# Start-up of the language-model tower kernel: regrouped weight loads, with the folded gate constant computed during the first pipeline steps

A Trainium2 kernel in raw Bass, reviewed for correctness before it was run.

## The reference

~~~python
import numpy as np
import jax
import jax.numpy as jnp
def _softmax(x, axis=-1):
    return jax.nn.softmax(x, axis=axis)
def _gelu(x):
    return jax.nn.gelu(x, approximate=True)
def _silu(x):
    return jax.nn.silu(x)
def _sigmoid(x):
    return jax.nn.sigmoid(x)
def _layernorm(x, axis=-1, eps=1e-05):
    m = jnp.mean(x, axis=axis, keepdims=True)
    v = jnp.var(x, axis=axis, keepdims=True)
    return (x - m) / jnp.sqrt(v + eps)
def _scatter_add(tgt, idx, src, axis=0):
    return tgt.at[idx].add(src)
def _segment_sum(src, seg, n):
    return jax.ops.segment_sum(src, seg, n)
kernel_name = 'mk_lm_tower_d1_tok_ids256_r4_c7116a'
def setup_inputs(seed: int=0):
    np.random.seed(seed)
    _w = jnp.asarray
    def _rec_inputs():
        import jax
        import jax.numpy as jnp
        _rk = jax.random.key(seed)
        x = jax.random.randint(jax.random.fold_in(_rk, 1), (64, 128), 0, 1024, jnp.int32)
        return x
    x = _rec_inputs()
    def _L0_tok_setup():
        import jax, jax.numpy as jnp
        import numpy as np
        SEQ_LEN = 1024
        EMB = 64
        BATCH = 4
        def _naive_softmax(s):
            e = jnp.exp(s)
            return e / jnp.sum(e, axis=-1, keepdims=True)
        key = jax.random.key(seed)
        k_x, k_e, k_q, k_k, k_v = jax.random.split(key, 5)
        scale = 0.02
        x = jax.random.randint(k_x, (BATCH, SEQ_LEN), 0, SEQ_LEN)
        emb_table = jax.random.normal(k_e, (SEQ_LEN, EMB), dtype=jnp.float32)
        Wq = jax.random.normal(k_q, (EMB, EMB), dtype=jnp.float32) * scale
        Wk = jax.random.normal(k_k, (EMB, EMB), dtype=jnp.float32) * scale
        Wv = jax.random.normal(k_v, (EMB, EMB), dtype=jnp.float32) * scale
        bq = jnp.zeros((EMB,), dtype=jnp.float32)
        bk = jnp.zeros((EMB,), dtype=jnp.float32)
        bv = jnp.zeros((EMB,), dtype=jnp.float32)
        return {'x': x, 'emb_table': emb_table, 'Wq': Wq, 'bq': bq, 'Wk': Wk, 'bk': bk, 'Wv': Wv, 'bv': bv}
    _L0_tok_all = _L0_tok_setup()
    _L0_tok_in = {k: v for k, v in _L0_tok_all.items() if k in ('emb_table', 'Wq', 'bq', 'Wk', 'bk', 'Wv', 'bv')}
    del _L0_tok_all
    def _L0_attn_setup():
        import math
        import jax, jax.numpy as jnp
        import numpy as np
        EPS_DIV = 1e-07
        EPS_NORM = 1e-12
        def _l2_normalize(x, axis):
            n = jnp.sqrt(jnp.sum(x * x, axis=axis, keepdims=True))
            return x / jnp.maximum(n, EPS_NORM)
        key = jax.random.key(seed)
        ks = jax.random.split(key, 5)
        b, N, C = (8, 1024, 64)
        x = jax.random.normal(ks[0], (b, N, C), dtype=jnp.float32)
        W_qkv = jax.random.normal(ks[1], (C, 3 * C), dtype=jnp.float32) * (1.0 / math.sqrt(C))
        b_qkv = jax.random.normal(ks[2], (3 * C,), dtype=jnp.float32) * 0.02
        W_out = jax.random.normal(ks[3], (C, C), dtype=jnp.float32) * (1.0 / math.sqrt(C))
        b_out = jax.random.normal(ks[4], (C,), dtype=jnp.float32) * 0.02
        return {'x': x, 'W_qkv': W_qkv, 'b_qkv': b_qkv, 'W_out': W_out, 'b_out': b_out}
    _L0_attn_all = _L0_attn_setup()
    _L0_attn_in = {k: v for k, v in _L0_attn_all.items() if k in ('W_qkv', 'b_qkv', 'W_out', 'b_out')}
    del _L0_attn_all
    def _L0_ffn_setup():
        import jax, jax.numpy as jnp
        import numpy as np
        B, S, H, F, E, K = (8, 1024, 64, 128, 16, 2)
        EPS = 1e-05
        key = jax.random.key(seed)
        ks = jax.random.split(key, 9)
        sc = 0.02
        return {'x': jax.random.normal(ks[0], (B, S, H), dtype=jnp.float32), 'gate_w': jax.random.normal(ks[1], (H, E), dtype=jnp.float32) * sc, 'gate_b': jnp.zeros((E,), dtype=jnp.float32), 'w1': jax.random.normal(ks[2], (E, H, F), dtype=jnp.float32) * sc, 'b1': jnp.zeros((E, F), dtype=jnp.float32), 'w2': jax.random.normal(ks[3], (E, F, H), dtype=jnp.float32) * sc, 'b2': jnp.zeros((E, H), dtype=jnp.float32), 'gamma': jnp.ones((H,), dtype=jnp.float32), 'beta': jnp.zeros((H,), dtype=jnp.float32)}
    _L0_ffn_all = _L0_ffn_setup()
    _L0_ffn_in = {k: v for k, v in _L0_ffn_all.items() if k in ('gate_w', 'gate_b', 'w1', 'b1', 'w2', 'b2', 'gamma', 'beta')}
    del _L0_ffn_all
    return {'x': x, 'L0_tok_emb_table': _L0_tok_in['emb_table'], 'L0_tok_Wq': _L0_tok_in['Wq'], 'L0_tok_bq': _L0_tok_in['bq'], 'L0_tok_Wk': _L0_tok_in['Wk'], 'L0_tok_bk': _L0_tok_in['bk'], 'L0_tok_Wv': _L0_tok_in['Wv'], 'L0_tok_bv': _L0_tok_in['bv'], 'L0_attn_W_qkv': _L0_attn_in['W_qkv'], 'L0_attn_b_qkv': _L0_attn_in['b_qkv'], 'L0_attn_W_out': _L0_attn_in['W_out'], 'L0_attn_b_out': _L0_attn_in['b_out'], 'L0_ffn_gate_w': _L0_ffn_in['gate_w'], 'L0_ffn_gate_b': _L0_ffn_in['gate_b'], 'L0_ffn_w1': _L0_ffn_in['w1'], 'L0_ffn_b1': _L0_ffn_in['b1'], 'L0_ffn_w2': _L0_ffn_in['w2'], 'L0_ffn_b2': _L0_ffn_in['b2'], 'L0_ffn_gamma': _L0_ffn_in['gamma'], 'L0_ffn_beta': _L0_ffn_in['beta']}
def reference(x, L0_tok_emb_table, L0_tok_Wq, L0_tok_bq, L0_tok_Wk, L0_tok_bk, L0_tok_Wv, L0_tok_bv, L0_attn_W_qkv, L0_attn_b_qkv, L0_attn_W_out, L0_attn_b_out, L0_ffn_gate_w, L0_ffn_gate_b, L0_ffn_w1, L0_ffn_b1, L0_ffn_w2, L0_ffn_b2, L0_ffn_gamma, L0_ffn_beta):
    import jax
    import jax.numpy as jnp
    def _L0_tok_ref(x, emb_table, Wq, bq, Wk, bk, Wv, bv):
        import jax, jax.numpy as jnp
        import numpy as np
        SEQ_LEN = 1024
        EMB = 64
        BATCH = 4
        def _naive_softmax(s):
            e = jnp.exp(s)
            return e / jnp.sum(e, axis=-1, keepdims=True)
        emb = emb_table[x]
        q = emb @ Wq + bq
        k = emb @ Wk + bk
        v = emb @ Wv + bv
        inv = 1.0 / jnp.sqrt(jnp.float32(EMB))
        score = jnp.einsum('bse,bte->bst', q, k) * inv
        attn = _naive_softmax(score)
        return jnp.einsum('bst,bte->bse', attn, v)
    def _L0_attn_ref(x, W_qkv, b_qkv, W_out, b_out):
        import math
        import jax, jax.numpy as jnp
        import numpy as np
        EPS_DIV = 1e-07
        EPS_NORM = 1e-12
        def _l2_normalize(x, axis):
            n = jnp.sqrt(jnp.sum(x * x, axis=axis, keepdims=True))
            return x / jnp.maximum(n, EPS_NORM)
        b, N, C = x.shape
        qkv = x @ W_qkv + b_qkv
        q, k, v = jnp.split(qkv, 3, axis=2)
        q = q - jnp.mean(q, axis=2, keepdims=True)
        k = k - jnp.mean(k, axis=2, keepdims=True)
        q2 = q * q
        k2 = k * k
        q2s = jnp.sum(q2, axis=2, keepdims=True)
        k2s = jnp.sum(k2, axis=2, keepdims=True)
        k2 = _l2_normalize(k2 / (k2s + EPS_DIV), axis=-2)
        q2 = _l2_normalize(q2 / (q2s + EPS_DIV), axis=-1)
        kv = jnp.einsum('bnc,bnd->bcd', k2, v)
        t2 = jnp.einsum('bnc,bcd->bnd', q2, kv) / math.sqrt(N)
        attn = v + t2
        return attn @ W_out + b_out
    def _L0_ffn_ref(x, gate_w, gate_b, w1, b1, w2, b2, gamma, beta):
        import jax, jax.numpy as jnp
        import numpy as np
        B, S, H, F, E, K = (8, 1024, 64, 128, 16, 2)
        EPS = 1e-05
        gate_logits = x @ gate_w + gate_b
        topk_vals, topk_idx = jax.lax.top_k(gate_logits, K)
        topk_w = jax.nn.softmax(topk_vals, axis=-1)
        h = jax.nn.relu(jnp.einsum('bsh,ehf->bsef', x, w1) + b1)
        expert_out = jnp.einsum('bsef,efh->bseh', h, w2) + b2
        sel = jnp.take_along_axis(expert_out, topk_idx[:, :, :, None], axis=2)
        moe = jnp.sum(topk_w[..., None] * sel, axis=2)
        y = x + moe
        mu = jnp.mean(y, axis=-1, keepdims=True)
        var = jnp.var(y, axis=-1, keepdims=True)
        return (y - mu) / jnp.sqrt(var + EPS) * gamma + beta
    h = _L0_tok_ref(x, L0_tok_emb_table, L0_tok_Wq, L0_tok_bq, L0_tok_Wk, L0_tok_bk, L0_tok_Wv, L0_tok_bv)
    h = h + _L0_attn_ref(_layernorm(h, axis=-1), L0_attn_W_qkv, L0_attn_b_qkv, L0_attn_W_out, L0_attn_b_out)
    h = h + _L0_ffn_ref(_layernorm(h, axis=-1), L0_ffn_gate_w, L0_ffn_gate_b, L0_ffn_w1, L0_ffn_b1, L0_ffn_w2, L0_ffn_b2, L0_ffn_gamma, L0_ffn_beta)
    return h
_drawn_inputs = setup_inputs
def setup_inputs(seed=0):
    import zlib
    import numpy as np
    out = dict(_drawn_inputs(seed))
    spreads = {'L0_tok_bq': (0.0, 0.8),
     'L0_tok_bk': (0.0, 0.8),
     'L0_tok_bv': (0.0, 0.1),
     'L0_ffn_gate_b': (0.0, 0.786),
     'L0_ffn_b1': (0.0, 0.8),
     'L0_ffn_b2': (0.0, 0.8),
     'L0_ffn_gamma': (1.0, 0.2),
     'L0_ffn_beta': (0.0, 0.516)}
    factors = {'L0_tok_Wq': 8.0,
     'L0_tok_Wk': 8.0,
     'L0_attn_b_qkv': 2.976,
     'L0_attn_b_out': 8.0,
     'L0_ffn_gate_w': 5.505,
     'L0_ffn_w1': 8.0,
     'L0_ffn_w2': 8.0}
    for name, (base, spread) in spreads.items():
        noise = np.random.default_rng([zlib.crc32(name.encode()), seed]).standard_normal(out[name].shape)
        drawn = base * np.exp(spread * noise) if base else spread * noise
        out[name] = jnp.asarray(drawn.astype(out[name].dtype))
    for name, factor in factors.items():
        out[name] = (out[name] * factor).astype(out[name].dtype)
    return out
~~~

## The kernel before

This version passed the check below.

Parts that the change does not touch are left out, as marked.

~~~python
from contextlib import ExitStack
import concourse.bass as bass
from concourse import mybir
F32 = mybir.dt.float32
F32R = mybir.dt.float32r
I32 = mybir.dt.int32
U32 = mybir.dt.uint32
ACT = mybir.ActivationFunctionType
ALU = mybir.AluOpType
AX = mybir.AxisListType
P = 128
CHUNK = 4
PAIRS = CHUNK // 2
SLOTS = 8
Z_BANKS = 3
RING = 4
PARTS = 4
LN_EPS = 1e-5
SUM_EPS = 1e-7
NORM_EPS = 1e-12
class Chunk:
    def __init__(self, number, half, parity):
        self.number, self.half, self.parity = number, half, parity
    def at(self, per_chunk, n):
        return self.number * per_chunk + n
    def before(self, per_chunk, n=None):
        if isinstance(self.number, int) and self.number == 0:
            return None
        return (self.number - 1) * per_chunk + (per_chunk if n is None else n)
class Step:
    def __init__(self, k, chunks, m=None):
        def chunk(off):
            n = k + off
            if m is not None:
                return Chunk(2 * m + n, m + n // 2, n % 2)
            return Chunk(n, n // 2, n % 2) if 0 <= n < chunks else None
        self.old, self.moe, self.gate, self.linear, self.attend, self.fetch = (chunk(o) for o in range(-1, 5))
        self.at = {"old": self.old, "moe": self.moe, "gate": self.gate, "linear": self.linear,
                   "attend": self.attend, "fetch": self.fetch}
def steps(engine, chunks, body):
    first, last = 2, (chunks - 4) // 2 * 2
    for k in range(-4, first):
        body(Step(k, chunks))
    with engine.Fori(first // 2, last // 2) as m:
# ... lines 45 to 48 left out
def wait(engine, semaphore, value):
    if value is not None:
        engine.wait_ge(semaphore, value)
def build(nc, x, emb, Wq, bq, Wk, bk, Wv, bv, W_qkv, b_qkv, W_out, b_out,
          gate_w, gate_b, w1, b1, w2, b2, gamma, beta, out):
    SEQS, T = x.shape
    VOCAB, C = emb.shape
    E, _, F = w1.shape
    CHUNKS = SEQS // CHUNK
    TOK = CHUNK * T
    VT = VOCAB // P
    GW = 200
    assert T == P and F == P and C == 64 and E == 2 * SLOTS and CHUNKS % 2 == 0
    SCORE_SCALE = float(C) ** -0.5
    KV_SCALE = float(T) ** -0.5
    SMALL = 16 * 12
    N_CONST = 13
    gates_dram = [nc.dram_tensor(f"gates{i}", (E, TOK), F32, kind="Internal").ap() for i in range(2)]
    table = nc.dram_tensor("qkv_table", (VOCAB, 3 * C), F32, kind="Internal").ap()
    with ExitStack() as ctx:
        def sb(name, shape, dt=F32):
            return ctx.enter_context(nc.sbuf_tensor(name, shape, dt))
        def ps(name):
            return ctx.enter_context(nc.psum_tensor(name, [P, 512], F32))
        def sem(name):
            return ctx.enter_context(nc.semaphore(name))
        bank_a, bank_b, bank_c, bank_d, bank_acc = (ps(n) for n in ("bank_a", "bank_b", "bank_c", "bank_d", "bank_acc"))
        bank_z = [ps(f"bank_z{i}") for i in range(Z_BANKS)]
        table_banks = [bank_b, bank_c, bank_z[1], bank_z[2]]
        ident = sb("ident", [P, P])
        ident2 = sb("ident2", [P, C])
# ... lines 80 to 84 left out
        tok_w = sb("tok_w", [C + 1, 3 * C])
        qkv_w = sb("qkv_w", [C + 1, 3 * C])
        wout = sb("wout", [C, C])
        wv_t = sb("wv_t", [C, C + 1])
        qk_mean = sb("qk_mean", [C + 1, 2])
        gate_s = sb("gate_s", [P, E])
        gate_parts = sb("gate_parts", [P, 2 * E], F32R)
        gate_bias = sb("gate_bias", [P, E])
        w1_raw = sb("w1_raw", [P, E * F])
        w1_hi = sb("w1_hi", [P, E * F], F32R)
        w1_lo = sb("w1_lo", [P, E * F], F32R)
        w2_s = sb("w2_s", [P, E, C])
        b1_s = sb("b1_s", [E, F])
        b1_neg = sb("b1_neg", [P, E])
        b1_diag = sb("b1_diag", [P, E, E])
        b2_s = sb("b2_s", [E, C])
        gate_const = sb("gate_const", [E, C])
        out_bias = sb("out_bias", [P, C])
        gamma_s = sb("gamma_s", [P, C])
        beta_s = sb("beta_s", [P, C])
        emb_s = sb("emb_s", [P, VT, C])
        emb_t = sb("emb_t", [C + 1, VOCAB])
# ... lines 107 to 156 left out
        yn = sb("yn", [P, CHUNK, C])
        yg = sb("yg", [P, CHUNK, C])
        res = sb("res", [P, CHUNK, C])
        stats = [sb(f"stats{i}", [P, CHUNK, 6]) for i in range(3)]
        mv = [sb(f"mv{i}", [P, CHUNK, 2]) for i in range(3)]
        var = [sb(f"var{i}", [P, CHUNK]) for i in range(3)]
        neg_mean = [sb(f"neg_mean{i}", [P, CHUNK]) for i in range(3)]
        rstd = [sb(f"rstd{i}", [P, CHUNK]) for i in range(3)]
        shift = [sb(f"shift{i}", [P, CHUNK]) for i in range(3)]
        x_in = sem("x_in")
        emb_in = sem("emb_in")
        tokw_in = sem("tokw_in")
        small_in = sem("small_in")
        w1_in = sem("w1_in")
        const_set = sem("const_set")
        x_f_set = sem("x_f_set")
        x_turned = sem("x_turned")
        tok_set = sem("tok_set")
        emb_turned = sem("emb_turned")
        emb_t_set = sem("emb_t_set")
        table_mm = sem("table_mm")
        table_ev = sem("table_ev")
        table_out = sem("table_out")
        centred = sem("centred")
        split = sem("split")
        b_turned = sem("b_turned")
        b1_set = sem("b1_set")
        fused = sem("fused")
        fused_set = sem("fused_set")
        qk_turned = sem("qk_turned")
        scored = sem("scored")
        pv_done = sem("pv_done")
        x1_turned = sem("x1_turned")
        qkv_done = sem("qkv_done")
        kv_done = sem("kv_done")
        q_turned = sem("q_turned")
        t2_done = sem("t2_done")
        x3_turned = sem("x3_turned")
        logits_done = sem("logits_done")
        gates_turned = sem("gates_turned")
# ... lines 197 to 237 left out
        stored = sem("stored")
        N_Q, N_K, N_LN, N_GATE = 4, 2, 4, 7 + 2 * CHUNK
        def fixed(engine):
            engine.nop(nofuse=True)
        block = ctx.enter_context(nc.Block())
        @block.sync
        def _(sp):
            sp.dma_start(emb_s[:], emb.rearrange("(t p) c -> p t c", p=P)).then_inc(emb_in, 16)
            sp.dma_start(x_s[:], x).then_inc(x_in, 16)
            for i, (w, b) in enumerate(((Wq, bq), (Wk, bk), (Wv, bv))):
                sp.dma_start(tok_w[0:C, i * C:(i + 1) * C], w).then_inc(tokw_in, 16)
                sp.dma_start(tok_w[C:C + 1, i * C:(i + 1) * C], b.rearrange("(a c) -> a c", a=1)).then_inc(tokw_in, 16)
            sp.dma_start(qkv_w[0:C, :], W_qkv).then_inc(small_in, 16)
            sp.dma_start(qkv_w[C:C + 1, :], b_qkv.rearrange("(a c) -> a c", a=1)).then_inc(small_in, 16)
            sp.dma_start(wout[:], W_out).then_inc(small_in, 16)
            sp.dma_start(out_bias[:], b_out.partition_broadcast(P)).then_inc(small_in, 16)
            sp.dma_start(b1_s[:], b1).then_inc(small_in, 16)
            sp.dma_start(b2_s[:], b2).then_inc(small_in, 16)
            sp.dma_start(w2_s[:], w2.rearrange("e f c -> f e c")).then_inc(small_in, 16)
            for half in range(2):
                sp.dma_start(gate_s[half * C:(half + 1) * C, :], gate_w).then_inc(small_in, 16)
                sp.dma_start(w1_raw[half * C:(half + 1) * C, :].rearrange("c (e f) -> c e f", e=E),
                             w1.rearrange("e c f -> c e f")).then_inc(w1_in, 16)
            sp.dma_start(gate_bias[:], gate_b.partition_broadcast(P)).then_inc(small_in, 16)
            sp.dma_start(gamma_s[:], gamma.partition_broadcast(P)).then_inc(small_in, 16)
            sp.dma_start(beta_s[:], beta.partition_broadcast(P)).then_inc(small_in, 16)
            for t in range(0, VT, 2):
                sp.wait_ge(table_ev, t + 2)
                sp.dma_start(table[t * P:(t + 2) * P, :].rearrange("(t p) c -> p t c", p=P), table_s[:, t:t + 2, :])\
                  .then_inc(table_out, 16)
            def body(st):
                if st.gate:
                    c = st.gate
                    sp.wait_ge(gates_copied, c.at(1, 1))
                    fixed(sp)
                    if not (isinstance(c.number, int) and c.number < 2):
                        sp.wait_ge(hidden_ready, (c.number - 1) * E)
                    sp.dma_start(gates_dram[c.parity], gates_t[c.parity][:]).then_inc(gates_out[c.parity], 16)
                    sp.wait_ge(gates_out[c.parity], 16 * (c.half + 1))
                    n = E // PARTS
                    for i in range(PARTS):
                        rows = gates_dram[c.parity][i * n:(i + 1) * n, :].rearrange("e t -> (e t)")
                        sp.dma_start(spread[c.parity][:, i * n * TOK:(i + 1) * n * TOK], rows.partition_broadcast(P))\
                          .then_inc(spread_in[c.parity][i], 16)
                if st.old:
                    c = st.old
                    sp.wait_ge(res_done, c.at(1, 1))
                    fixed(sp)
                    rows = out[bass.ds(c.number * CHUNK, CHUNK), :, :].rearrange("s t c -> t s c")
                    sp.dma_start(rows, res[:]).then_inc(stored, 16)
            steps(sp, CHUNKS, body)
            sp.wait_ge(stored, 16 * CHUNKS)
        @block.gpsimd
        def _(pool):
# ... lines 292 to 304 left out
            nc.gpsimd.memset(ones[:], 1.0).then_inc(const_set, 1)
            nc.gpsimd.memset(b1_diag[:], 0.0).then_inc(const_set, 1)
            nc.gpsimd.memset(x1[:, :, C:C + 1], 1.0).then_inc(const_set, 1)
            nc.gpsimd.memset(gath[0][:, :, 3 * C:3 * C + 1], 1.0).then_inc(const_set, 1)
# ... lines 309 to 311 left out
            def gather(c, first, last):
                if first == 0:
                    if not (isinstance(c.number, int) and c.number < 2):
                        pool.wait_ge(pv_done, c.number - 1)
                        pool.wait_ge(gathered[c.parity], 16 * CHUNK * c.half)
                    nc.gpsimd.tensor_copy(rows_now[c.parity][:], tok_id[:, bass.ds(c.number * CHUNK, CHUNK)])\
                      .then_inc(rows_set, 1)
                    pool.wait_ge(rows_set, c.at(1, 1))
                    fixed(pool)
                for s in range(first, last):
                    nc.gpsimd.indirect_dma_start(
                        gath[c.parity][:, s, 0:3 * C], None, table,
                        bass.IndirectOffsetOnAxis(ap=rows_now[c.parity][:, s:s + 1], axis=0),
                    ).then_inc(gathered[c.parity], 16)
            def ln_factors(i, c):
                pool.wait_ge(ln_stat[i], c.at(2 * CHUNK, 2 * CHUNK))
                fixed(pool)
                nc.gpsimd.tensor_scalar(var[i][:], mv[i][:, :, 1], LN_EPS, None, ALU.add).then_inc(ln_pool[i], 1)
                nc.gpsimd.tensor_scalar(neg_mean[i][:], mv[i][:, :, 0], -1.0, None, ALU.mult).then_inc(ln_pool[i], 1)
                pool.wait_ge(ln_pool[i], c.at(N_LN, 1))
                nc.gpsimd.tensor_tensor(rstd[i][:], var[i][:], minus_half[:], ALU.pow).then_inc(ln_pool[i], 1)
# ... lines 333 to 339 left out
            def q_factors(c):
                pool.wait_ge(q4_done, c.at(CHUNK, CHUNK))
                fixed(pool)
                nc.gpsimd.tensor_scalar(q4_max[:], q4_sum[:], NORM_EPS ** 2, None, ALU.max).then_inc(q_pool, 1)
                pool.wait_ge(q_pool, c.at(3, 1))
                nc.gpsimd.tensor_tensor(q_rn[:], q4_max[:], minus_half[:], ALU.pow).then_inc(q_pool, 1)
                pool.wait_ge(q_pool, c.at(3, 2))
                wait(pool, q2n_done, c.before(CHUNK))
                nc.gpsimd.tensor_tensor(q_scale[:], q_rn[:], sq_rec[:, 0:CHUNK], ALU.mult).then_inc(q_pool, 1)
            def k_factors(c):
                pool.wait_ge(k_step, c.at(N_K, 1))
                nc.gpsimd.tensor_tensor(k_rn[:], k_max[:], minus_half[:, 0:PAIRS], ALU.pow).then_inc(k_pool, 1)
            def add_out_bias(c):
                if isinstance(c.number, int) and c.number == 0:
                    pool.wait_ge(small_in, SMALL)
                pool.wait_ge(h1_step, c.at(2, 2))
                if not (isinstance(c.number, int) and c.number < 2):
                    pool.wait_ge(h2_done, 2 * (c.number - 1))
                nc.gpsimd.tensor_tensor(h1b[c.parity][:], h1[:], out_bias[:].unsqueeze(1).to_broadcast([P, CHUNK, C]),
                                        ALU.add).then_inc(h1b_done, 1)
            def add_beta(c):
                pool.wait_ge(h2_done, c.at(2, 2))
                if not (isinstance(c.number, int) and c.number < 2):
                    pool.wait_ge(res_done, c.number - 1)
                nc.gpsimd.tensor_tensor(h2b[c.parity][:], h2[c.parity][:],
                                        beta_s[:].unsqueeze(1).to_broadcast([P, CHUNK, C]),
                                        ALU.add).then_inc(h2b_done, 1)
            def make_gates(c):
                pool.wait_ge(gate_step, c.at(N_GATE, N_GATE))
# ... lines 369 to 371 left out
                wait(pool, gates_turned, c.before(1))
                nc.gpsimd.tensor_tensor(gates[:], weighed[:, :, 0, :], weighed[:, :, 1, :], ALU.add)\
                  .then_inc(pool_gate, 1)
            def result(c):
                pool.wait_ge(yn_done, c.at(CHUNK, CHUNK))
                nc.gpsimd.tensor_tensor(yg[:], yn[:], gamma_s[:].unsqueeze(1).to_broadcast([P, CHUNK, C]),
                                        ALU.mult).then_inc(yg_done, 1)
                pool.wait_ge(yg_done, c.at(1, 1))
                wait(pool, stored, c.before(16))
                nc.gpsimd.tensor_tensor(res[:], yg[:], h2b[c.parity][:], ALU.add).then_inc(res_done, 1)
            def body(st):
                if st.gate:
                    low_parts(st.gate)
                if st.fetch:
                    gather(st.fetch, 0, 3)
# ... lines 387 to 394 left out
                if st.fetch:
                    gather(st.fetch, 3, 4)
                if st.gate:
                    make_gates(st.gate)
                if st.attend:
# ... lines 400 to 408 left out
        def _(act):
# ... lines 410 to 474 left out
            def copy_x3(c):
                act.wait_ge(x3_turned, c.at(1, 1))
                if not (isinstance(c.number, int) and c.number < 2):
                    act.wait_ge(hidden_used, (c.number - 1) * E)
                nc.scalar.copy(x3_t[c.parity][:], bank_d[:]).then_inc(x3_copied, 1)
            def exp_gap(c):
                act.wait_ge(gate_step, c.at(N_GATE, 3 + 2 * CHUNK))
                nc.scalar.activation(gap_exp[:], gap[:], ACT.Exp).then_inc(gap_done, 1)
            def copy_gates(c):
                act.wait_ge(gates_turned, c.at(1, 1))
                if not (isinstance(c.number, int) and c.number < 2):
                    act.wait_ge(gates_out[c.parity], 16 * c.half)
                    act.wait_ge(hidden_used, (c.number - 1) * E)
                nc.scalar.copy(gates_t[c.parity][:], bank_a[0:E, :]).then_inc(gates_copied, 1)
            def norm_y(c):
                wait(act, yg_done, c.before(1))
                normalise(2, c, yn, y, yn_done)
            plan = [(copy_acc, "old"), (copy_x3, "gate"), (exp_scores, "attend"),
                    (fourth_q, "linear"), (fourth_k, "linear"), (norm_q, "linear"), (exp_gap, "gate"),
                    (copy_q, "linear"), (copy_gates, "gate"), (norm_h1, "attend"),
                    (copy_x1, "attend"), (norm_y, "old"), (square_qk, "attend"),
                    (copy_qk, "fetch"), (norm_h2, "linear")]
# ... lines 497 to 500 left out
            steps(act, CHUNKS, body)
        @block.vector
        def _(dve):
            dve.wait_ge(x_in, 16)
            nc.vector.tensor_copy(x_f[:], x_s[:]).then_inc(x_f_set, 1)
            nc.vector.memset(emb_t[C:C + 1, :], 1.0).then_inc(emb_t_set, 1)
            dve.wait_ge(x_turned, 1)
            nc.vector.tensor_copy(tok_id[:], bank_d[:, 0:SEQS]).then_inc(tok_set, 1)
            for half in range(2):
                dve.wait_ge(emb_turned, 1 + half)
                nc.vector.tensor_copy(emb_t[0:C, half * 512:(half + 1) * 512],
                                      (bank_a if half == 0 else bank_acc)[0:C, :]).then_inc(emb_t_set, 1)
            dve.wait_ge(small_in, SMALL)
            nc.vector.tensor_reduce(qk_mean[:], qkv_w[:, 0:2 * C].rearrange("p (a c) -> p a c", a=2), AX.X, ALU.add)\
              .then_inc(centred, 1)
            dve.wait_ge(centred, 1)
            nc.vector.tensor_scalar(qk_mean[:], qk_mean[:], 1.0 / C, None, ALU.mult).then_inc(centred, 1)
            dve.wait_ge(centred, 2)
            for i in range(2):
                nc.vector.tensor_scalar(qkv_w[:, i * C:(i + 1) * C], qkv_w[:, i * C:(i + 1) * C],
                                        qk_mean[:, i:i + 1], None, ALU.subtract).then_inc(centred, 1)
            dve.wait_ge(b_turned, 1)
            nc.vector.tensor_copy(wv_t[:], bank_z[0][0:C, 0:C + 1]).then_inc(b1_set, 1)
            nc.vector.tensor_scalar(b1_neg[:], bank_z[0][:, 128:128 + E], -1.0, None, ALU.mult).then_inc(b1_set, 1)
            dve.wait_ge(const_set, N_CONST)
            nc.vector.tensor_copy(b1_diag[:].rearrange("p a b -> p (a b)")[:, 0:E * E:E + 1],
                                  bank_z[0][:, 128:128 + E]).then_inc(b1_set, 1)
            dve.wait_ge(fused, 1)
            nc.vector.tensor_copy(qkv_w[:, 2 * C:3 * C], bank_z[1][0:C + 1, 0:C]).then_inc(fused_set, 1)
            dve.wait_ge(fused, 2)
            nc.vector.tensor_tensor(gate_const[:], bank_z[2][0:E, 0:C], b2_s[:], ALU.add).then_inc(fused_set, 1)
            nc.vector.tensor_copy(ident2_r[:], ident2[:]).then_inc(split, 1)
            nc.vector.tensor_copy(gate_parts[:, 0:E], gate_s[:]).then_inc(split, 1)
            dve.wait_ge(split, 2)
            nc.vector.tensor_tensor(gate_parts[:, E:2 * E], gate_s[:], gate_parts[:, 0:E].bitcast(F32), ALU.subtract)\
              .then_inc(split, 1)
            dve.wait_ge(w1_in, 32)
            nc.vector.tensor_copy(w1_hi[:], w1_raw[:]).then_inc(split, 1)
            dve.wait_ge(split, 4)
            nc.vector.tensor_tensor(w1_lo[:], w1_raw[:], w1_hi[:].bitcast(F32), ALU.subtract).then_inc(split, 1)
            def ln_stats(i, c, src):
                for s in range(CHUNK):
                    nc.vector.bn_stats(stats[i][:, s, :], src[:, s, :]).then_inc(ln_stat[i], 1)
            def ln_means(i, c):
                dve.wait_ge(ln_stat[i], c.at(2 * CHUNK, CHUNK))
# ... lines 546 to 549 left out
            def expert(c, e):
                dve.wait_ge(z_ready, c.at(E, e + 1))
                if e % (E // PARTS) == 0:
                    dve.wait_ge(spread_in[c.parity][e // (E // PARTS)], 16 * (c.half + 1))
                if e >= RING or c.before(E) is not None:
                    dve.wait_ge(hidden_used, c.at(E, e - RING + 1))
                nc.vector.scalar_tensor_tensor(hidden[e % RING][:], bank_z[e % Z_BANKS][:], b1_neg[:, e:e + 1],
                                               spread[c.parity][:, e * TOK:(e + 1) * TOK],
                                               ALU.max, ALU.mult).then_inc(hidden_ready, 1)
# ... lines 559 to 574 left out
            def sum_squares(c):
                dve.wait_ge(squared, c.at(2, 2))
                nc.vector.tensor_reduce(sq_sum[:].rearrange("p (a s) -> p s a", a=2),
                                        sq[:].rearrange("p s (a c) -> p s a c", a=2), AX.X, ALU.add).then_inc(q_step, 1)
            def invert_sums(c):
                dve.wait_ge(q_step, c.at(N_Q, 1))
                nc.vector.tensor_scalar(sq_sum[:], sq_sum[:], SUM_EPS, None, ALU.add).then_inc(q_step, 1)
                dve.wait_ge(q_step, c.at(N_Q, 2))
                wait(dve, q_pool, c.before(3))
# ... lines 584 to 601 left out
            def residual(c):
                dve.wait_ge(t2_done, c.at(1, 1))
                dve.wait_ge(h1b_done, c.at(1, 1))
                if not (isinstance(c.number, int) and c.number < 2):
                    dve.wait_ge(h2b_done, c.number - 1)
                for half, bank in ((0, bank_b), (1, bank_c)):
                    v_part = bank[:, 0:2 * 3 * C].rearrange("p (s n) -> p s n", s=2)[:, :, 2 * C:3 * C]
# ... lines 609 to 637 left out
            def choose(c):
# ... lines 639 to 643 left out
                dve.wait_ge(gap_done, c.at(1, 1))
                nc.vector.tensor_scalar(gap_sum[:], gap_exp[:], 1.0, None, ALU.add).then_inc(gate_step, 1)
                dve.wait_ge(gate_step, c.at(N_GATE, 5 + 2 * CHUNK))
                nc.vector.reciprocal(top_w[:, :, 0], gap_sum[:]).then_inc(gate_step, 1)
# ... lines 648 to 650 left out
            def add_halves(c):
                dve.wait_ge(acc_turned, c.at(1, 1))
                wait(dve, yn_done, c.before(CHUNK))
                nc.vector.tensor_reduce(y[:], bank_a[:].rearrange("p (s a c) -> p s c a", s=CHUNK, a=2), AX.X, ALU.add)\
                  .then_inc(y_done, 1)
            def y_stats(c):
# ... lines 657 to 660 left out
            plan = [
# ... lines 662 to 664 left out
                [(scale_k, "linear")],
                [(add_gate_bias, "gate"), (prob_sums, "attend"), (add_parts, "gate")],
                [(attended, "attend"), (largest, "gate"), (k_norms, "linear")],
                [(places, "gate")],
                [(norm_kv, "linear"), (h1_stats, "attend"), (choose, "gate")],
                [(second_weight, "gate"), (h1_means, "attend"), (add_halves, "old")],
                [(y_stats, "old")],
                [(y_means, "old")],
                [(residual, "linear")],
                [(h2_stats, "linear")],
                [(h2_means, "linear")],
                [],
                [],
            ]
            def body(st):
                for e in range(E):
                    if st.moe:
                        expert(st.moe, e)
                    for what, stage in plan[e]:
                        if st.at[stage]:
                            what(st.at[stage])
            steps(dve, CHUNKS, body)
        @block.tensor
        def _(pe):
            pe.wait_ge(const_set, N_CONST)
            pe.wait_ge(x_f_set, 1)
            pe.transpose(bank_d[:, 0:SEQS], x_f[:], ident[0:SEQS, 0:SEQS]).then_inc(x_turned, 1)
            pe.wait_ge(emb_in, 16)
            for t in range(VT):
                bank = bank_a if t < VT // 2 else bank_acc
                ins = pe.transpose(bank[0:C, t % (VT // 2) * P:(t % (VT // 2) + 1) * P], emb_s[:, t, :], ident[:])
                if t % (VT // 2) == VT // 2 - 1:
                    ins.then_inc(emb_turned, 1)
            pe.wait_ge(tokw_in, 6 * 16)
            for t in range(VT):
                pe.wait_ge(emb_t_set, 2 + t // (VT // 2))
                if t >= 4:
                    pe.wait_ge(table_ev, t - 3)
                pe.matmul(table_banks[t % 4][:, 0:3 * C], emb_t[:, t * P:(t + 1) * P], tok_w[:],
                          start=True, stop=True).then_inc(table_mm, 1)
            pe.wait_ge(small_in, SMALL)
            pe.wait_ge(table_ev, VT)
            pe.transpose(bank_z[0][0:C, 0:C + 1], qkv_w[:, 2 * C:3 * C], ident[0:C + 1, 0:C + 1])
            pe.transpose(bank_z[0][:, 128:128 + E], b1_s[:], ident[0:E, 0:E]).then_inc(b_turned, 1)
            pe.wait_ge(b1_set, 3)
            pe.matmul(bank_z[1][0:C + 1, 0:C], wv_t[:], wout[:], start=True, stop=True).then_inc(fused, 1)
            for e in range(E):
                ins = pe.matmul(bank_z[2][0:E, 0:C], b1_diag[:, e, :], w2_s[:, e, :], start=(e == 0), stop=(e == E - 1))
            ins.then_inc(fused, 1)
            pe.wait_ge(fused_set, 2)
            pe.wait_ge(centred, 4)
            def half_of(s):
                return s // PAIRS, s % PAIRS
            order = [0, 2, 1, 3]
            def turn_qk(st):
                c = st.fetch
                if st.attend:
                    pe.wait_ge(x1_copied, st.attend.at(1, 1))
                pe.wait_ge(gathered[c.parity], 64 * (c.half + 1))
                for s in range(CHUNK):
                    ins = pe.transpose(bank_a[:, s * P:(s + 1) * P], gath[c.parity][:, s, 0:2 * C], ident[:])
                ins.then_inc(qk_turned, 1)
            def scores(c):
                pe.wait_ge(qk_copied, c.at(2, 2))
                for s in range(CHUNK):
                    cols = slice(s * P, (s + 1) * P)
                    ins = pe.matmul(bank_a[:, cols], qk_t[:, 1, cols], qk_t[:, 0, cols], start=True, stop=True)
                ins.then_inc(scored, 1)
            def p_v(c):
                pe.wait_ge(exp_done, c.at(1, 1))
                for s in range(CHUNK):
                    ins = pe.matmul(bank_a[:, s * (C + 1):(s + 1) * (C + 1)], probs[:, s, :],
                                    gath[c.parity][:, s, 2 * C:3 * C + 1], start=True, stop=True)
                ins.then_inc(pv_done, 1)
            def turn_acc(st):
                pe.wait_ge(acc_copied, st.old.at(1, 1))
                if st.attend:
                    pe.wait_ge(h1_step, st.attend.at(2, 2))
                for s in range(CHUNK):
                    ins = pe.transpose(bank_a[:, s * P:(s + 1) * P], acc[:, s * P:(s + 1) * P], ident[:])
                ins.then_inc(acc_turned, 1)
            def turn_gates(st):
                pe.wait_ge(pool_gate, st.gate.at(2, 2))
                if st.old:
                    pe.wait_ge(y_done, st.old.at(1, 1))
                elif st.attend:
                    pe.wait_ge(h1_step, st.attend.at(2, 2))
                for s in range(CHUNK):
                    ins = pe.transpose(bank_a[0:E, s * P:(s + 1) * P], gates[:, s, :], ident[:])
                ins.then_inc(gates_turned, 1)
            def turn_x1(st):
                pe.wait_ge(x1_done, st.attend.at(CHUNK, CHUNK))
                if st.gate:
                    pe.wait_ge(gates_copied, st.gate.at(1, 1))
                for s in range(CHUNK):
                    ins = pe.transpose(bank_a[0:C + 1, s * P:(s + 1) * P], x1[:, s, :], ident[:])
                ins.then_inc(x1_turned, 1)
            def q_k_v(st):
                pe.wait_ge(x1_copied, st.attend.at(1, 1))
                if st.linear:
                    pe.wait_ge(h2_done, st.linear.at(2, 2))
                for s in range(CHUNK):
                    half, pair = half_of(s)
                    ins = pe.matmul((bank_b, bank_c)[half][:, pair * 3 * C:(pair + 1) * 3 * C],
                                    x1_t[:, s * P:(s + 1) * P], qkv_w[:], start=(pair == 0), stop=(pair == PAIRS - 1),
                                    skip_group_check=True)
                ins.then_inc(qkv_done, 1)
            def turn_x3(c):
                pe.wait_ge(x3_low, c.at(1, 1))
                for s in range(CHUNK):
                    ins = pe.transpose(bank_d[:, s * P:(s + 1) * P],
                                       x3_parts[:, s, :, :].rearrange("p a c -> p (a c)"), ident[:])
                ins.then_inc(x3_turned, 1)
            def gate_logits(c):
                pe.wait_ge(x3_copied, c.at(1, 1))
                for s in range(CHUNK):
                    ins = pe.matmul(bank_d[:, s * 2 * E:(s + 1) * 2 * E], x3_t[c.parity][:, s * P:(s + 1) * P],
                                    gate_parts[:], start=True, stop=True)
                ins.then_inc(logits_done, 1)
            def k_v(st):
                c = st.linear
                pe.wait_ge(v_copied, c.at(2, 2))
                pe.wait_ge(k4_done, c.at(1, 1))
                if st.gate:
                    pe.wait_ge(gate_step, st.gate.at(N_GATE, 2))
                for s in order:
                    half, pair = half_of(s)
                    rows = slice(half * C, (half + 1) * C)
                    pe.matmul(bank_d[rows, pair * C:(pair + 1) * C], k2[:, s, :], v[:, s, :], start=True, stop=True)
                    ins = pe.matmul(bank_d[rows, PAIRS * C + pair:PAIRS * C + pair + 1], k4[:, s, :], ones[:],
                                    start=True, stop=True)
                ins.then_inc(kv_done, 1)
            def turn_q(c):
                pe.wait_ge(q2n_done, c.at(CHUNK, CHUNK))
                pe.wait_ge(k_step, c.at(N_K, N_K))
                for pair in range(PAIRS):
                    ins = pe.transpose(bank_d[:, pair * P:(pair + 1) * P],
                                       q2n[:, pair, :, :].rearrange("p h c -> p (h c)"), ident[:])
                ins.then_inc(q_turned, 1)
            def add_t2(c):
                pe.wait_ge(q_copied, c.at(1, 1))
                for s in order:
                    half, pair = half_of(s)
                    rows = slice(half * C, (half + 1) * C)
                    at = pair * 3 * C + 2 * C
                    ins = pe.matmul((bank_b, bank_c)[half][:, at:at + C], q2n_t[rows, pair, :], kv[rows, pair, :],
                                    start=False, stop=True, skip_group_check=True)
                ins.then_inc(t2_done, 1)
            def hidden_mm(c, e):
                if e >= Z_BANKS:
                    pe.wait_ge(hidden_ready, c.at(E, e - Z_BANKS + 1))
                elif c.before(E) is not None:
                    last = max(n for n in range(E) if n % Z_BANKS == e % Z_BANKS)
                    pe.wait_ge(hidden_ready, c.before(E, last + 1))
                for i, w in enumerate((w1_hi, w1_lo)):
                    ins = pe.matmul(bank_z[e % Z_BANKS][:], w[:, e * F:(e + 1) * F], x3_t[c.parity][:],
                                    start=(i == 0), stop=(i == 1))
                ins.then_inc(z_ready, 1)
            def out_mm(c, j):
                if j == 0:
                    wait(pe, acc_copied, c.before(1))
                    pe.wait_ge(gates_copied, c.at(1, 1))
                    for half in range(2):
                        cols = slice(half * TOK // 2, (half + 1) * TOK // 2)
                        pe.matmul(bank_acc[half * C:(half + 1) * C, cols], gate_const[:], gates_t[c.parity][:, cols],
                                  start=True, stop=False, skip_group_check=True)
                    pe.matmul(bank_acc[0:C, :], ident2_r[:], x3_t[c.parity][:], start=False, stop=False,
                              skip_group_check=True)
                for e in (2 * j, 2 * j + 1):
                    half = e % 2
                    pe.wait_ge(hidden_ready, c.at(E, e + 1))
                    pe.matmul(bank_acc[half * C:(half + 1) * C, :], w2_s[:, e, :], hidden[e % RING][:],
                              start=False, stop=(e >= E - 2), skip_group_check=True).then_inc(hidden_used, 1)
            def of(stage, what):
                return stage, lambda st: what(st.at[stage])
            plan = [
                ([], [of("attend", scores)]),
                ([of("gate", turn_x3)], [of("gate", gate_logits)]),
                ([of("attend", p_v)], [("linear", k_v)]),
                ([], [("old", turn_acc)]),
                ([of("linear", turn_q)], []),
                ([of("linear", add_t2), ("gate", turn_gates)], []),
                ([], [("attend", turn_x1)]),
                ([("attend", q_k_v)], [("fetch", turn_qk)]),
            ]
            def body(st):
                if st.gate and isinstance(st.gate.number, int) and st.gate.number == 0:
                    pe.wait_ge(split, 5)
                for j in range(SLOTS):
                    if st.moe:
                        hidden_mm(st.moe, 2 * j)
                        hidden_mm(st.moe, 2 * j + 1)
                    for n in range(2):
                        if n == 1 and st.moe and j > 0:
                            out_mm(st.moe, j - 1)
                        for stage, what in plan[j][n]:
                            if st.at[stage]:
                                what(st)
                if st.moe:
                    out_mm(st.moe, SLOTS - 1)
            steps(pe, CHUNKS, body)
_INS = ["x", "L0_tok_emb_table", "L0_tok_Wq", "L0_tok_bq", "L0_tok_Wk", "L0_tok_bk", "L0_tok_Wv", "L0_tok_bv",
        "L0_attn_W_qkv", "L0_attn_b_qkv", "L0_attn_W_out", "L0_attn_b_out", "L0_ffn_gate_w", "L0_ffn_gate_b",
        "L0_ffn_w1", "L0_ffn_b1", "L0_ffn_w2", "L0_ffn_b2", "L0_ffn_gamma", "L0_ffn_beta"]
def kernel(**inputs):
# ... lines 870 to 875 left out
    for name in _INS:
        a = np.ascontiguousarray(inputs[name])
        arrays[f"in_{name}"] = a
        args.append(nc.dram_tensor(f"in_{name}", a.shape, _mybir.dt.from_np(a.dtype), kind="ExternalInput").ap())
    shape = (*inputs["x"].shape, inputs["L0_tok_emb_table"].shape[1])
    args.append(nc.dram_tensor("out_0", shape, _mybir.dt.float32, kind="ExternalOutput").ap())
# ... lines 882 to 885 left out
~~~

## The change

The single semaphore that covered twelve start-up loads is split by consumer into `attn_in`, `gate_in`, `w2_in` and `bias_in`. The attention weights are loaded first, and the expert, gate and bias loads are queued behind the stores of the qkv table. The matmuls and add that build `gate_const` leave the preamble and run in the unrolled steps k = -3 and k = -2, when the `bank_z` banks are otherwise idle. The first gathers and attention steps can then begin before the large expert weights have arrived.

~~~diff
--- before.py
+++ after.py
@@ -28,8 +28,9 @@
             return None
         return (self.number - 1) * per_chunk + (per_chunk if n is None else n)
 class Step:
     def __init__(self, k, chunks, m=None):
+        self.k = k if m is None else None
         def chunk(off):
             n = k + off
             if m is not None:
                 return Chunk(2 * m + n, m + n // 2, n % 2)
@@ -60,9 +61,8 @@
     GW = 200
     assert T == P and F == P and C == 64 and E == 2 * SLOTS and CHUNKS % 2 == 0
     SCORE_SCALE = float(C) ** -0.5
     KV_SCALE = float(T) ** -0.5
-    SMALL = 16 * 12
     N_CONST = 13
     gates_dram = [nc.dram_tensor(f"gates{i}", (E, TOK), F32, kind="Internal").ap() for i in range(2)]
     table = nc.dram_tensor("qkv_table", (VOCAB, 3 * C), F32, kind="Internal").ap()
     with ExitStack() as ctx:
@@ -165,9 +165,12 @@
         shift = [sb(f"shift{i}", [P, CHUNK]) for i in range(3)]
         x_in = sem("x_in")
         emb_in = sem("emb_in")
         tokw_in = sem("tokw_in")
-        small_in = sem("small_in")
+        attn_in = sem("attn_in")
+        gate_in = sem("gate_in")
+        w2_in = sem("w2_in")
+        bias_in = sem("bias_in")
         w1_in = sem("w1_in")
         const_set = sem("const_set")
         x_f_set = sem("x_f_set")
         x_turned = sem("x_turned")
@@ -180,8 +183,10 @@
         centred = sem("centred")
         split = sem("split")
         b_turned = sem("b_turned")
         b1_set = sem("b1_set")
+        const_mm = sem("const_mm")
+        const_done = sem("const_done")
         fused = sem("fused")
         fused_set = sem("fused_set")
         qk_turned = sem("qk_turned")
         scored = sem("scored")
@@ -246,26 +251,26 @@
             sp.dma_start(x_s[:], x).then_inc(x_in, 16)
             for i, (w, b) in enumerate(((Wq, bq), (Wk, bk), (Wv, bv))):
                 sp.dma_start(tok_w[0:C, i * C:(i + 1) * C], w).then_inc(tokw_in, 16)
                 sp.dma_start(tok_w[C:C + 1, i * C:(i + 1) * C], b.rearrange("(a c) -> a c", a=1)).then_inc(tokw_in, 16)
-            sp.dma_start(qkv_w[0:C, :], W_qkv).then_inc(small_in, 16)
-            sp.dma_start(qkv_w[C:C + 1, :], b_qkv.rearrange("(a c) -> a c", a=1)).then_inc(small_in, 16)
-            sp.dma_start(wout[:], W_out).then_inc(small_in, 16)
-            sp.dma_start(out_bias[:], b_out.partition_broadcast(P)).then_inc(small_in, 16)
-            sp.dma_start(b1_s[:], b1).then_inc(small_in, 16)
-            sp.dma_start(b2_s[:], b2).then_inc(small_in, 16)
-            sp.dma_start(w2_s[:], w2.rearrange("e f c -> f e c")).then_inc(small_in, 16)
-            for half in range(2):
-                sp.dma_start(gate_s[half * C:(half + 1) * C, :], gate_w).then_inc(small_in, 16)
-                sp.dma_start(w1_raw[half * C:(half + 1) * C, :].rearrange("c (e f) -> c e f", e=E),
-                             w1.rearrange("e c f -> c e f")).then_inc(w1_in, 16)
-            sp.dma_start(gate_bias[:], gate_b.partition_broadcast(P)).then_inc(small_in, 16)
-            sp.dma_start(gamma_s[:], gamma.partition_broadcast(P)).then_inc(small_in, 16)
-            sp.dma_start(beta_s[:], beta.partition_broadcast(P)).then_inc(small_in, 16)
+            sp.dma_start(qkv_w[0:C, :], W_qkv).then_inc(attn_in, 16)
+            sp.dma_start(qkv_w[C:C + 1, :], b_qkv.rearrange("(a c) -> a c", a=1)).then_inc(attn_in, 16)
+            sp.dma_start(wout[:], W_out).then_inc(attn_in, 16)
+            sp.dma_start(b1_s[:], b1).then_inc(attn_in, 16)
             for t in range(0, VT, 2):
                 sp.wait_ge(table_ev, t + 2)
                 sp.dma_start(table[t * P:(t + 2) * P, :].rearrange("(t p) c -> p t c", p=P), table_s[:, t:t + 2, :])\
                   .then_inc(table_out, 16)
+            for half in range(2):
+                sp.dma_start(gate_s[half * C:(half + 1) * C, :], gate_w).then_inc(gate_in, 16)
+                sp.dma_start(w1_raw[half * C:(half + 1) * C, :].rearrange("c (e f) -> c e f", e=E),
+                             w1.rearrange("e c f -> c e f")).then_inc(w1_in, 16)
+            sp.dma_start(w2_s[:], w2.rearrange("e f c -> f e c")).then_inc(w2_in, 16)
+            sp.dma_start(b2_s[:], b2).then_inc(w2_in, 16)
+            sp.dma_start(out_bias[:], b_out.partition_broadcast(P)).then_inc(bias_in, 16)
+            sp.dma_start(gate_bias[:], gate_b.partition_broadcast(P)).then_inc(gate_in, 16)
+            sp.dma_start(gamma_s[:], gamma.partition_broadcast(P)).then_inc(bias_in, 16)
+            sp.dma_start(beta_s[:], beta.partition_broadcast(P)).then_inc(bias_in, 16)
             def body(st):
                 if st.gate:
                     c = st.gate
                     sp.wait_ge(gates_copied, c.at(1, 1))
@@ -350,9 +355,9 @@
                 pool.wait_ge(k_step, c.at(N_K, 1))
                 nc.gpsimd.tensor_tensor(k_rn[:], k_max[:], minus_half[:, 0:PAIRS], ALU.pow).then_inc(k_pool, 1)
             def add_out_bias(c):
                 if isinstance(c.number, int) and c.number == 0:
-                    pool.wait_ge(small_in, SMALL)
+                    pool.wait_ge(bias_in, 3 * 16)
                 pool.wait_ge(h1_step, c.at(2, 2))
                 if not (isinstance(c.number, int) and c.number < 2):
                     pool.wait_ge(h2_done, 2 * (c.number - 1))
                 nc.gpsimd.tensor_tensor(h1b[c.parity][:], h1[:], out_bias[:].unsqueeze(1).to_broadcast([P, CHUNK, C]),
@@ -509,9 +514,9 @@
             for half in range(2):
                 dve.wait_ge(emb_turned, 1 + half)
                 nc.vector.tensor_copy(emb_t[0:C, half * 512:(half + 1) * 512],
                                       (bank_a if half == 0 else bank_acc)[0:C, :]).then_inc(emb_t_set, 1)
-            dve.wait_ge(small_in, SMALL)
+            dve.wait_ge(attn_in, 4 * 16)
             nc.vector.tensor_reduce(qk_mean[:], qkv_w[:, 0:2 * C].rearrange("p (a c) -> p a c", a=2), AX.X, ALU.add)\
               .then_inc(centred, 1)
             dve.wait_ge(centred, 1)
             nc.vector.tensor_scalar(qk_mean[:], qk_mean[:], 1.0 / C, None, ALU.mult).then_inc(centred, 1)
@@ -526,11 +531,10 @@
             nc.vector.tensor_copy(b1_diag[:].rearrange("p a b -> p (a b)")[:, 0:E * E:E + 1],
                                   bank_z[0][:, 128:128 + E]).then_inc(b1_set, 1)
             dve.wait_ge(fused, 1)
             nc.vector.tensor_copy(qkv_w[:, 2 * C:3 * C], bank_z[1][0:C + 1, 0:C]).then_inc(fused_set, 1)
-            dve.wait_ge(fused, 2)
-            nc.vector.tensor_tensor(gate_const[:], bank_z[2][0:E, 0:C], b2_s[:], ALU.add).then_inc(fused_set, 1)
             nc.vector.tensor_copy(ident2_r[:], ident2[:]).then_inc(split, 1)
+            dve.wait_ge(gate_in, 3 * 16)
             nc.vector.tensor_copy(gate_parts[:, 0:E], gate_s[:]).then_inc(split, 1)
             dve.wait_ge(split, 2)
             nc.vector.tensor_tensor(gate_parts[:, E:2 * E], gate_s[:], gate_parts[:, 0:E].bitcast(F32), ALU.subtract)\
               .then_inc(split, 1)
@@ -676,8 +680,13 @@
                 [],
                 [],
             ]
             def body(st):
+                if st.k == -2:
+                    dve.wait_ge(w2_in, 2 * 16)
+                    dve.wait_ge(const_mm, 1)
+                    nc.vector.tensor_tensor(gate_const[:], bank_z[2][0:E, 0:C], b2_s[:], ALU.add)\
+                      .then_inc(const_done, 1)
                 for e in range(E):
                     if st.moe:
                         expert(st.moe, e)
                     for what, stage in plan[e]:
@@ -701,18 +710,15 @@
                 if t >= 4:
                     pe.wait_ge(table_ev, t - 3)
                 pe.matmul(table_banks[t % 4][:, 0:3 * C], emb_t[:, t * P:(t + 1) * P], tok_w[:],
                           start=True, stop=True).then_inc(table_mm, 1)
-            pe.wait_ge(small_in, SMALL)
+            pe.wait_ge(attn_in, 4 * 16)
             pe.wait_ge(table_ev, VT)
             pe.transpose(bank_z[0][0:C, 0:C + 1], qkv_w[:, 2 * C:3 * C], ident[0:C + 1, 0:C + 1])
             pe.transpose(bank_z[0][:, 128:128 + E], b1_s[:], ident[0:E, 0:E]).then_inc(b_turned, 1)
             pe.wait_ge(b1_set, 3)
             pe.matmul(bank_z[1][0:C + 1, 0:C], wv_t[:], wout[:], start=True, stop=True).then_inc(fused, 1)
-            for e in range(E):
-                ins = pe.matmul(bank_z[2][0:E, 0:C], b1_diag[:, e, :], w2_s[:, e, :], start=(e == 0), stop=(e == E - 1))
-            ins.then_inc(fused, 1)
-            pe.wait_ge(fused_set, 2)
+            pe.wait_ge(fused_set, 1)
             pe.wait_ge(centred, 4)
             def half_of(s):
                 return s // PAIRS, s % PAIRS
             order = [0, 2, 1, 3]
@@ -847,11 +853,18 @@
                 ([], [("attend", turn_x1)]),
                 ([("attend", q_k_v)], [("fetch", turn_qk)]),
             ]
             def body(st):
-                if st.gate and isinstance(st.gate.number, int) and st.gate.number == 0:
+                if st.k == -1:
                     pe.wait_ge(split, 5)
+                    pe.wait_ge(const_done, 1)
                 for j in range(SLOTS):
+                    if st.k == -3 and j == 3:
+                        pe.wait_ge(w2_in, 2 * 16)
+                        for e in range(E):
+                            ins = pe.matmul(bank_z[2][0:E, 0:C], b1_diag[:, e, :], w2_s[:, e, :], start=(e == 0),
+                                            stop=(e == E - 1))
+                        ins.then_inc(const_mm, 1)
                     if st.moe:
                         hidden_mm(st.moe, 2 * j)
                         hidden_mm(st.moe, 2 * j + 1)
                     for n in range(2):
~~~

## The check

The check is the build for the chip, then a run in the instruction-level simulator with its race detector on. The run must end, and the outputs must be finite and agree with the reference within bounds. The ways it can end:

A. it passes
B. a data race: two accesses to the same memory (SBUF, PSUM or DRAM) that nothing orders, a PSUM bank conflict among them
C. a semaphore race: a wait that different increments can meet, or an increment or clear that is not ordered with a wait and can change what the wait sees
D. deadlock or hang: instructions wait on each other for ever, whether the build finds the cycle, the simulator stops, or the run times out
E. NaN or inf turns up in an output or on the way
F. wrong values: finite, but they differ from the reference by more than the check allows
G. a read of memory that was never written or still holds another tile's data, or an access out of bounds
H. the build refuses the kernel: no space, an operand or instruction that the hardware rules do not allow, or a check of the builder such as low-precision accumulation
I. the chip stops the program with an error

## The review, before the run

**Load counts against waits.**
- `attn_in` has four loads: two into `qkv_w`, then `wout` and `b1_s`. VectorE and TensorE both wait for `4 * 16`.
- `gate_in` has three: two halves of `gate_s`, plus `gate_bias`. VectorE waits for `3 * 16`.
- `w2_in` has two: `w2_s` and `b2_s`. Both waiters use `2 * 16`.
- `bias_in` has three: `out_bias`, `gamma_s` and `beta_s`. GpSimd waits for `3 * 16`.

Every wait asks for the full total, so no partial sum of DMAs in flight can satisfy it.

**Each loaded buffer against its readers.**
- `qkv_w`, `wout` and `b1_s` are read only after `attn_in`.
- `gate_s` is read in VectorE's preamble after `gate_in`. `gate_bias` is used by `add_gate_bias` in VectorE's plan, later in the same stream.
- `out_bias` is first used in `add_out_bias` for chunk 0, which carries the `bias_in` wait. `gamma_s` and `beta_s` are read later on the same engine.
- `w2_s` is first read by the constant matmuls after `w2_in`. `out_mm` follows on TensorE from k = 0.
- `b2_s` is read by VectorE after its own `w2_in` wait.

**`bank_z[2]`, the place deserving the least trust.** It serves the table, then the constant, then hidden activations.
- Table to constant: TensorE passes `pe.wait_ge(table_ev, VT)` in the preamble, so all evacuations are done before k = -3.
- Constant to VectorE read: the last of sixteen consecutive matmuls increments `const_mm`. VectorE waits for 1 at k = -2.
- VectorE read to reuse: `st.moe` is chunk k, so the first `hidden_mm` is at k = 0. For chunk 0 and e = 2 it has no wait of its own. TensorE has already passed `pe.wait_ge(const_done, 1)` at k = -1, which orders both this write and the `gate_const` read in `out_mm`.
- The group starts at e = 0 and stops at e = 15 with no other writer of the bank between, so accumulation is sound.

**`b1_diag`.** TensorE's `pe.wait_ge(b1_set, 3)` is still in the preamble, before the moved matmuls.

**`fused` and `fused_set`.** Each now has one increment, and each visible wait asks for 1. The operation removed between the two old `fused_set` increments was only the `gate_const` add, so no other ordering went with it. `bank_z[1]` is still released by `fused_set`.

**`split`.** It still receives five increments: `ident2_r`, two for `gate_parts`, `w1_hi` and `w1_lo`. `st.k == -1` is exactly the step whose gate chunk is 0, so the wait has not moved.

**Trips.** `self.k` is None when `m` is given, so no register-numbered `Fori` body can match. Unrolled steps run from -4 to 1, and the tail has positive k. Each special block is emitted once per engine.

**Deadlock.**
- SP now waits for `table_ev` 2, 4, 6 and 8 before the gate, w1, w2 and bias loads. The visible table chain needs `emb_in`, `tokw_in`, `const_set` and VectorE's `emb_t_set` copies. Those copies precede every VectorE wait on a delayed load.
- TensorE's preamble needs `attn_in`, issued before SP's first table wait, plus VectorE work up to `fused_set`, which precedes VectorE's `gate_in` wait.
- At k = -3, j = 3, TensorE waits only for SP's load, having finished `p_v` of chunk 0. VectorE waits for `const_mm` at the start of k = -2, and TensorE needs nothing from VectorE's k = -2 to reach that increment. There is no cycle.

**Build and numerics.** Shapes, dtypes and arithmetic are unchanged. Five semaphores are added net, out of the 256 on the core, of which some are reserved. The residual risk is an omitted line that still names `small_in` or expects the old count of 2.

Chances: A 93%, B 2%, C 1%, D 2%, E 0.3%, F 0.5%, G 0.4%, H 0.6%, I 0.2%.

Forecast: A

## The result

The version passed the check.

## Why

The run passed, so the counts and orders below held under the race detector. No earlier try and no run with a part left out is shown. Each slip named below is reasoned from the code and not run.

**Bank reuse.** `bank_z[2]` holds table rows, then the constant, then hidden activations.
- `pe.wait_ge(table_ev, VT)` closes the table use before TensorE leaves its preamble.
- The sixteen matmuls end with `ins.then_inc(const_mm, 1)`, and VectorE reads the bank only after `dve.wait_ge(const_mm, 1)`.
- `moe` has offset 0, so the first `hidden_mm` comes at k = 0. For chunk 0, `before` returns None, so e = 2 has no wait of its own.
- Its order comes from `pe.wait_ge(const_done, 1)` at k = -1, earlier in TensorE's stream. Without that line the order would rest on less direct waits, such as the one in `k_v` at k = -1 for `gate_step`, whose printed increments are on VectorE after this add.

**Counts.** `fused_set` lost one increment, and TensorE's wait fell from 2 to 1. Left at 2, it would never be met and TensorE would hang in its preamble. The four load groups have 4, 3, 2 and 3 DMAs, and their waits ask for `4 * 16`, `3 * 16`, `2 * 16` and `3 * 16`. The Trainium skill's DMA page says that only the full count shows that the data has landed and that DMAs on one queue are not ordered. Full totals meet that rule. `b2_s` is covered twice: by VectorE's own `w2_in` wait, and through `const_mm`, which follows TensorE's `w2_in` wait.

**Loads behind SP's table waits.** SP waits for `table_ev` before it issues the gate, w1, w2 and bias loads. The table matmuls need `emb_in`, `tokw_in`, `const_set` and `emb_t_set`, none of which depends on those loads. Had the `tok_w` loads been moved there as well, SP would wait for evacuations of matmuls that wait for SP.

**Placement of the moved blocks.** Attend has offset 3, so chunk 0 attends at k = -3. TensorE's block at j = 3 follows `p_v` of chunk 0, planned at j = 2. VectorE waits for `const_mm` at the start of k = -2, and TensorE gets there without VectorE's k = -2 work. If TensorE's block had stood at k = -1 instead, `q_k_v` at k = -2 would wait for `h2_done` of chunk 0. The increments of `h2_done` are not printed. They must follow from `residual`, the step that forms h2, which VectorE's plan puts after that wait. Each engine would then wait for the other.

**Once only.** `self.k` is None when `m` is given, so a `Fori` body matches no special step.

**Old names.** Every engine body is traced when the kernel is built. A left-out line on that path that still named `small_in` or `SMALL` would have stopped the build, so the pass excludes it.

**Not settled.** The ScalarE code that must evacuate the table is left out, as are the lines between the table stores and the gathers. The pass shows that they work, not how. No timing is shown, so any gain in start-up time is unmeasured. VectorE still waits for `gate_in` and `w1_in` before its first step, which bounds how early its share of attention can start.

## On a chip

By the skill's DMA page, loads may finish in an order that the simulator need not reproduce; the code's full-count waits cover this for every regrouped load that is printed. The left-out path from the table stores to the gathers, and whether the new load order saves time on a chip, rest on nothing shown.

## The review in hindsight

The forecast was right. The deciding step followed the bank across all its uses: "For chunk 0 and e = 2 it has no wait of its own. TensorE has already passed `pe.wait_ge(const_done, 1)` at k = -1". That found an access with no local protection and closed it with a line earlier in the same engine's stream.

The deadlock section also did its work. It placed moved waits, such as VectorE's for `const_mm`, in their engine's code order and asked what the other engine needs to reach the matching increment.

Two steps were thinner than they read. The words "the tail has positive k" rest on lines of `steps` that are not printed. They follow if the tail starts at `last`: with 64 sequences and `CHUNK = 4` there are 16 chunks, so `last` is 12. The review also did not say who increments `table_ev`. VectorE's printed preamble does not, TensorE and SP cannot evacuate PSUM, and GpSimd has no access to it, which leaves ScalarE, whose code is left out. Naming that would have shown that SP's delayed loads depend on ScalarE code that is not printed.

The residual risk it kept, an omitted line that still names `small_in`, is excluded by the pass.

## What to carry to other kernels

When one load semaphore is split by consumer, recount the DMAs of each new group and make every wait ask for the full total, since DMAs issued in order on a queue need not complete in that order. When work moves from a preamble into pipeline steps, list every later user of its PSUM bank and find the wait that covers a first trip with no guard of its own. When loads are queued behind a wait, check that nothing that wait needs is among them. Put the producer's block and the consumer's wait in each engine's code order before ruling out a cycle.
